# Prologue reordering on the Scalar and Vector engines: first layernorm pipelined by chunk, early Exp table load, per-buffer waits for the V stores

A Trainium2 kernel in raw Bass, reviewed for correctness before it was run.

## The reference

~~~python
import numpy as np
import jax
import jax.numpy as jnp
def _softmax(x, axis=-1):
    return jax.nn.softmax(x, axis=axis)
def _gelu(x):
    return jax.nn.gelu(x, approximate=True)
def _silu(x):
    return jax.nn.silu(x)
def _sigmoid(x):
    return jax.nn.sigmoid(x)
def _layernorm(x, axis=-1, eps=1e-05):
    m = jnp.mean(x, axis=axis, keepdims=True)
    v = jnp.var(x, axis=axis, keepdims=True)
    return (x - m) / jnp.sqrt(v + eps)
def _scatter_add(tgt, idx, src, axis=0):
    return tgt.at[idx].add(src)
def _segment_sum(src, seg, n):
    return jax.ops.segment_sum(src, seg, n)
kernel_name = 'mk_sandwich_d1_jaxref_r8_60c4e7'
def setup_inputs(seed: int=0):
    np.random.seed(seed)
    _w = jnp.asarray
    def _L0_attn_setup():
        import jax, jax.numpy as jnp
        import numpy as np
        N_HEADS = 16
        D_MODEL = 128
        D_HEAD = 64
        MAX_SEQ_LEN = 128
        def _pos_bias(rel_pos_bias, T):
            i = jnp.arange(T)[:, None]
            j = jnp.arange(T)[None, :]
            idx = jnp.clip(MAX_SEQ_LEN - 1 - (i - j), 0, MAX_SEQ_LEN - 1)
            bias = rel_pos_bias[:, idx]
            return jnp.where((j <= i)[None], bias, 0.0)
        key = jax.random.key(seed)
        ks = jax.random.split(key, 7)
        std = np.sqrt(2.0 / (D_MODEL + D_HEAD)).astype(np.float32)
        hd = N_HEADS * D_HEAD
        Wq = jax.random.normal(ks[0], (D_MODEL, hd), jnp.float32) * std
        Wk = jax.random.normal(ks[1], (D_MODEL, hd), jnp.float32) * std
        Wv = jax.random.normal(ks[2], (D_MODEL, hd), jnp.float32) * std
        Wo = jax.random.normal(ks[3], (hd, D_MODEL), jnp.float32) * (1.0 / np.sqrt(hd))
        bo = jnp.zeros((D_MODEL,), jnp.float32)
        rel_pos_bias = jax.random.normal(ks[4], (N_HEADS, MAX_SEQ_LEN), jnp.float32) * 0.02
        x = jax.random.normal(ks[5], (4, 128, D_MODEL), jnp.float32)
        return {'x': x, 'Wq': Wq, 'Wk': Wk, 'Wv': Wv, 'Wo': Wo, 'bo': bo, 'rel_pos_bias': rel_pos_bias}
    _L0_attn_in = _L0_attn_setup()
    def _L0_ffn_setup():
        import jax, jax.numpy as jnp
        import numpy as np
        import math
        N_EMBD = 128
        HIDDEN = 4 * N_EMBD
        N_EXPERTS = 8
        TOP_K = 2
        B, T = (4, 256)
        def new_gelu(x):
            c = math.sqrt(2.0 / math.pi)
            return 0.5 * x * (1.0 + jnp.tanh(c * (x + 0.044715 * x * x * x)))
        def _moe_forward(x, Wfc_s, bfc_s, Wproj_s, bproj_s, Wr, Wfc, bfc, Wproj, bproj):
            Bb, Tt, C = x.shape
            xf = x.reshape(Bb * Tt, C)
            N = Bb * Tt
            shared = new_gelu(xf @ Wfc_s + bfc_s) @ Wproj_s + bproj_s
            logits = xf @ Wr
            probs = jax.nn.softmax(logits, axis=-1)
            topk_p, topk_i = jax.lax.top_k(probs, TOP_K)
            topk_p = topk_p / jnp.sum(topk_p, axis=-1, keepdims=True)
            gate = jnp.zeros((N, N_EXPERTS), dtype=xf.dtype)
            gate = gate.at[jnp.arange(N)[:, None], topk_i].add(topk_p)
            routed = jnp.zeros_like(xf)
            for e in range(N_EXPERTS):
                h = new_gelu(xf @ Wfc[e] + bfc[e]) @ Wproj[e] + bproj[e]
                routed = routed + h * gate[:, e:e + 1]
            return (shared + routed).reshape(Bb, Tt, C)
        key = jax.random.key(seed)
        ks = jax.random.split(key, 10)
        s = 0.02
        return {'x': jax.random.normal(ks[0], (B, T, N_EMBD), dtype=jnp.float32), 'Wfc_s': jax.random.normal(ks[1], (N_EMBD, HIDDEN), dtype=jnp.float32) * s, 'bfc_s': jnp.zeros((HIDDEN,), dtype=jnp.float32), 'Wproj_s': jax.random.normal(ks[2], (HIDDEN, N_EMBD), dtype=jnp.float32) * s, 'bproj_s': jnp.zeros((N_EMBD,), dtype=jnp.float32), 'Wr': jax.random.normal(ks[3], (N_EMBD, N_EXPERTS), dtype=jnp.float32) * s, 'Wfc': jax.random.normal(ks[4], (N_EXPERTS, N_EMBD, HIDDEN), dtype=jnp.float32) * s, 'bfc': jnp.zeros((N_EXPERTS, HIDDEN), dtype=jnp.float32), 'Wproj': jax.random.normal(ks[5], (N_EXPERTS, HIDDEN, N_EMBD), dtype=jnp.float32) * s, 'bproj': jnp.zeros((N_EXPERTS, N_EMBD), dtype=jnp.float32)}
    _L0_ffn_in = _L0_ffn_setup()
    _d = {'L0_attn_x': _L0_attn_in['x'], 'L0_attn_Wq': _L0_attn_in['Wq'], 'L0_attn_Wk': _L0_attn_in['Wk'], 'L0_attn_Wv': _L0_attn_in['Wv'], 'L0_attn_Wo': _L0_attn_in['Wo'], 'L0_attn_bo': _L0_attn_in['bo'], 'L0_attn_rel_pos_bias': _L0_attn_in['rel_pos_bias'], 'L0_ffn_Wfc_s': _L0_ffn_in['Wfc_s'], 'L0_ffn_bfc_s': _L0_ffn_in['bfc_s'], 'L0_ffn_Wproj_s': _L0_ffn_in['Wproj_s'], 'L0_ffn_bproj_s': _L0_ffn_in['bproj_s'], 'L0_ffn_Wr': _L0_ffn_in['Wr'], 'L0_ffn_Wfc': _L0_ffn_in['Wfc'], 'L0_ffn_bfc': _L0_ffn_in['bfc'], 'L0_ffn_Wproj': _L0_ffn_in['Wproj'], 'L0_ffn_bproj': _L0_ffn_in['bproj']}
    _x0 = _d['L0_attn_x']
    _d['L0_attn_x'] = jax.random.normal(jax.random.fold_in(jax.random.key(seed), 1), (2, 1024, 128), dtype=_x0.dtype)
    del _x0
    return _d
def reference(L0_attn_x, L0_attn_Wq, L0_attn_Wk, L0_attn_Wv, L0_attn_Wo, L0_attn_bo, L0_attn_rel_pos_bias, L0_ffn_Wfc_s, L0_ffn_bfc_s, L0_ffn_Wproj_s, L0_ffn_bproj_s, L0_ffn_Wr, L0_ffn_Wfc, L0_ffn_bfc, L0_ffn_Wproj, L0_ffn_bproj):
    def _L0_attn_ref(x, Wq, Wk, Wv, Wo, bo, rel_pos_bias):
        import jax, jax.numpy as jnp
        import numpy as np
        N_HEADS = 16
        D_MODEL = 128
        D_HEAD = 64
        MAX_SEQ_LEN = 128
        def _pos_bias(rel_pos_bias, T):
            i = jnp.arange(T)[:, None]
            j = jnp.arange(T)[None, :]
            idx = jnp.clip(MAX_SEQ_LEN - 1 - (i - j), 0, MAX_SEQ_LEN - 1)
            bias = rel_pos_bias[:, idx]
            return jnp.where((j <= i)[None], bias, 0.0)
        B, T, _ = x.shape
        H, dh = (N_HEADS, D_HEAD)
        q = (x @ Wq).reshape(B, T, H, dh).transpose(0, 2, 1, 3)
        k = (x @ Wk).reshape(B, T, H, dh).transpose(0, 2, 1, 3)
        v = (x @ Wv).reshape(B, T, H, dh).transpose(0, 2, 1, 3)
        logits = jnp.einsum('bhqd,bhkd->bhqk', q, k)
        i = jnp.arange(T)[:, None]
        j = jnp.arange(T)[None, :]
        causal = jnp.where(j > i, -jnp.inf, 0.0)
        logits = logits + causal[None, None] + _pos_bias(rel_pos_bias, T)[None]
        logits = logits / dh
        probs = jax.nn.softmax(logits, axis=-1)
        out = jnp.einsum('bhqk,bhkd->bhqd', probs, v)
        out = out.transpose(0, 2, 1, 3).reshape(B, T, H * dh)
        return out @ Wo + bo
    def _L0_ffn_ref(x, Wfc_s, bfc_s, Wproj_s, bproj_s, Wr, Wfc, bfc, Wproj, bproj):
        import jax, jax.numpy as jnp
        import numpy as np
        import math
        N_EMBD = 128
        HIDDEN = 4 * N_EMBD
        N_EXPERTS = 8
        TOP_K = 2
        B, T = (4, 256)
        def new_gelu(x):
            c = math.sqrt(2.0 / math.pi)
            return 0.5 * x * (1.0 + jnp.tanh(c * (x + 0.044715 * x * x * x)))
        def _moe_forward(x, Wfc_s, bfc_s, Wproj_s, bproj_s, Wr, Wfc, bfc, Wproj, bproj):
            Bb, Tt, C = x.shape
            xf = x.reshape(Bb * Tt, C)
            N = Bb * Tt
            shared = new_gelu(xf @ Wfc_s + bfc_s) @ Wproj_s + bproj_s
            logits = xf @ Wr
            probs = jax.nn.softmax(logits, axis=-1)
            topk_p, topk_i = jax.lax.top_k(probs, TOP_K)
            topk_p = topk_p / jnp.sum(topk_p, axis=-1, keepdims=True)
            gate = jnp.zeros((N, N_EXPERTS), dtype=xf.dtype)
            gate = gate.at[jnp.arange(N)[:, None], topk_i].add(topk_p)
            routed = jnp.zeros_like(xf)
            for e in range(N_EXPERTS):
                h = new_gelu(xf @ Wfc[e] + bfc[e]) @ Wproj[e] + bproj[e]
                routed = routed + h * gate[:, e:e + 1]
            return (shared + routed).reshape(Bb, Tt, C)
        return _moe_forward(x, Wfc_s, bfc_s, Wproj_s, bproj_s, Wr, Wfc, bfc, Wproj, bproj)
    x = L0_attn_x
    x = x + _layernorm(_L0_attn_ref(_layernorm(x, axis=-1), L0_attn_Wq, L0_attn_Wk, L0_attn_Wv, L0_attn_Wo, L0_attn_bo, L0_attn_rel_pos_bias), axis=-1)
    x = x + _layernorm(_L0_ffn_ref(_layernorm(x, axis=-1), L0_ffn_Wfc_s, L0_ffn_bfc_s, L0_ffn_Wproj_s, L0_ffn_bproj_s, L0_ffn_Wr, L0_ffn_Wfc, L0_ffn_bfc, L0_ffn_Wproj, L0_ffn_bproj), axis=-1)
    return x
_drawn_inputs = setup_inputs
def setup_inputs(seed=0):
    import zlib
    import numpy as np
    out = dict(_drawn_inputs(seed))
    spreads = {'L0_attn_bo': (0.0, 0.1),
     'L0_ffn_bfc_s': (0.0, 0.1),
     'L0_ffn_bproj_s': (0.0, 0.1),
     'L0_ffn_bfc': (0.0, 0.1),
     'L0_ffn_bproj': (0.0, 0.1)}
    factors = {'L0_attn_rel_pos_bias': 48.251}
    for name, (base, spread) in spreads.items():
        noise = np.random.default_rng([zlib.crc32(name.encode()), seed]).standard_normal(out[name].shape)
        drawn = base * np.exp(spread * noise) if base else spread * noise
        out[name] = jnp.asarray(drawn.astype(out[name].dtype))
    for name, factor in factors.items():
        out[name] = (out[name] * factor).astype(out[name].dtype)
    return out
~~~

## The kernel before

This version passed the check below.

Parts that the change does not touch are left out, as marked.

~~~python
from contextlib import ExitStack
import concourse.bass as bass
from concourse import mybir
def transformer_block(
    nc: bass.Bass,
    x: bass.AP,
    Wq: bass.AP,
    Wk: bass.AP,
    Wv: bass.AP,
    Wo: bass.AP,
    bo: bass.AP,
    rel_pos_bias: bass.AP,
    Wfc_s: bass.AP,
    bfc_s: bass.AP,
    Wproj_s: bass.AP,
    bproj_s: bass.AP,
    Wr: bass.AP,
    Wfc: bass.AP,
    bfc: bass.AP,
    Wproj: bass.AP,
    bproj: bass.AP,
    out: bass.AP,
):
    f32 = mybir.dt.float32
    f32r = mybir.dt.float32r
    ALU = mybir.AluOpType
    ACT = mybir.ActivationFunctionType
    AX = mybir.AxisListType.X
    P = 128
    B, T, D = x.shape
    H, R = rel_pos_bias.shape
    HD = Wq.shape[1]
    DH = HD // H
    NB = B * T // P
    QB = T // P
    GELU_EARLY = 1
    AQ = 2
    AO = 2
    DI = 2
    DS = 2
    DQ = 2
    PF = 0
    SPO = 0
    HI_BY_ACT = 3
    S = B * QB
    CH = 4
    W = CH * P
    NC = QB // CH
    E = Wr.shape[1]
    NE = E + 1
    HID = Wfc_s.shape[1]
    HB = HID // P
    NCH = NB // CH
    EPS = 1e-5
    MASKED = 1e30
    SCALE = -1.0 / DH
    assert (P, D, R, DH, B, NC) == (128, 128, 128, 64, 2, 2)
    LAG_PE = 2
    LAG_ACT = 2
    LAG_DVE = 2
    GROUPS = [1 if i < CH else 2 for i in range(QB)]
    G_UNIT = sum(GROUPS)
    G_HEAD = B * G_UNIT
    def group_of(s, g):
        return (s // QB) * G_UNIT + sum(GROUPS[: s % QB]) + g
    PV_SLOT = {}
    WO_SLOT = {}
    PV0 = [7, 8, 9, 9]
    PV1 = [11, 11, 11, 11, 13, 13, 13, 13]
    WO = [11, 15]
    QK = [0, 1]
# ... lines 72 to 76 left out
    QK_SLOT = {QK[0]: (0, 1, 0), QK[1]: (0, 1, 1), QB + QK[0]: (1, 0, 0), QB + QK[1]: (1, 0, 1)}
    TAIL = max(WO_SLOT) + 1
    NORMS = ([(0, CH * c) for c in range(NCH)] + [(n, QB * b) for b in range(B) for n in (1, 2)]
             + [(3, CH * c) for c in range(NCH)])
    norms_to = lambda n, lo: NORMS.index((n, lo)) + 1
    SHARED_USE = sorted([(s, "qk", n, b, half) for s, (n, b, half) in QK_SLOT.items()]
                        + [(s % S, "wo", -(s // S), b, c) for s, (b, c) in WO_SLOT.items()])
    assert len({u[0] for u in SHARED_USE}) == len(SHARED_USE)
    N_TURN = H * 2 * P // W
    v_dram = nc.dram_tensor("v_scratch", (B * T, HD), f32, kind="Internal").ap()
    gate_dram = nc.dram_tensor("gate_scratch", (E, B * T), f32, kind="Internal").ap()
    bias_dram = nc.dram_tensor("bias_scratch", (H, 3 * P), f32, kind="Internal").ap()
    ctx = ExitStack()
    with ctx:
        def sb(name, shape, dt=f32):
            return ctx.enter_context(nc.sbuf_tensor(name, shape, dt))
        def pb(name, shape):
            return ctx.enter_context(nc.psum_tensor(name, shape, f32))
        def sem(name):
            return ctx.enter_context(nc.semaphore(name))
# ... lines 97 to 127 left out
        var_eps = sb("var_eps", [P, NB])
        std = sb("std", [P, NB])
        newton = sb("newton", [P, NB])
        rstd = sb("rstd", [P, NB])
        wv_hi = pT_hi[1][:, 0:2, :].rearrange("p a b -> p (a b)")
        wv_lo = pT_lo[1][:, 0:2, :].rearrange("p a b -> p (a b)")
# ... lines 134 to 201 left out
        v_evac_dve = sem("v_evac_dve")
        v_stored = [sem(f"v_stored{r}") for r in range(4)]
        zeros_ready = sem("zeros_ready")
        wqk_hi_done = sem("wqk_hi_done")
# ... lines 206 to 260 left out
        def _(sp):
# ... lines 262 to 272 left out
            def store_v(t):
                sp.wait_ge(v_evac_act, t + 1)
                sp.wait_ge(v_evac_dve, t + 1)
                sp.dma_start(v_dram[t * P:(t + 1) * P, :], probs[t % 4][:]).then_inc(v_stored[t % 4], 16)
            def load_v(h, b):
                src = bass.AP(v_dram.tensor, h * DH + b * T * HD, [[HD, P], [P * HD, QB], [1, DH]])
# ... lines 279 to 287 left out
            def head(h, last=False):
                if not (isinstance(h, int) and h == 0):
                    sp.wait_ge(v_ready, h * B)
                if SPO:
# ... lines 292 to 303 left out
            for r in range(4):
                sp.wait_ge(v_stored[r], 16 * (NB // 4))
            load_v(0, 0)
            head(0)
# ... lines 308 to 321 left out
            def load_gates(e, i):
                if not (isinstance(e, int) and e <= 2):
                    sp.wait_ge(gated_ready, (e - 1) * NCH)
                sp.dma_start(gate_rows[i], bass.AP(gate_dram.tensor, (e - 1) * (B * T), [[0, P], [1, B * T]]))\
# ... lines 326 to 344 left out
        def _(pool):
# ... lines 346 to 363 left out
                pool.sem_inc(pool_passed, 1)
                pool.tensor_copy(bias_b[b][:], bias_all[:, h, :]).then_inc(bias_ready, 1)
            def zero_pads():
                for c in range(NC):
                    for part in (pT_hi, pT_lo):
                        zero = part[c][:, CH * c + CH - 1, (CH - 2) * P:(CH - 1) * P]
                        pool.tensor_scalar(zero, ident[:], 0.0, None, ALU.mult).then_inc(zeros_ready, 1)
            def split_v(h, b):
                n = h * B + b
                pool.wait_ge(v_loaded[b], h * 16 + 16)
                pool.sem_inc(pool_passed, 1)
                pool.tensor_copy(v_hl[b][:, :, 0:DH], v_raw[b][:]).then_inc(v_hi_done, 1)
                pool.wait_ge(v_hi_done, n + 1)
                pool.tensor_tensor(v_hl[b][:, :, DH:2 * DH], v_raw[b][:], v_hl[b][:, :, 0:DH],
                                   ALU.subtract).then_inc(v_ready, 1)
            def add_head(h, b, c):
                n = h * (B * NC) + b * NC + c
                pool.wait_ge(wo_scaled, n + 1)
                if not (isinstance(n, int) and n == 0):
                    pool.wait_ge(acc_added, n)
                blocks = slice(QB * b + CH * c, QB * b + CH * (c + 1))
                pool.tensor_tensor(acc[:, blocks, :], acc[:, blocks, :],
                                   head_out[c][:].rearrange("p (t d) -> p t d", d=D), ALU.add)\
                    .then_inc(acc_added, 1)
            def slot(h, s, carried, last):
                if carried and s + S in WO_SLOT:
                    add_head(h - 1, *WO_SLOT[s + S])
                if s in WO_SLOT:
                    add_head(h, *WO_SLOT[s])
                if s == 1:
                    if carried:
                        pool.wait_ge(min_ready, h * S)
                    take_bias(h, 1)
                if s == 5:
                    pool.wait_ge(qk_psum, h * (2 * B) + 2 * B)
                    if not last:
                        split_wqk(h + 1)
                    if carried:
                        pool.wait_ge(oT_psum, h * (B * NC))
                    split_v(h, 1)
                if s == QB and not last:
                    pool.wait_ge(min_ready, h * S + QB)
                    take_bias(h + 1, 0)
                if s == QB + 5 and not last:
                    pool.wait_ge(oT_psum, h * (B * NC) + NC)
                    split_v(h + 1, 0)
            pool.wait_ge(wqk_loaded, 32)
            pool.wait_ge(wqk_scaled, 1)
            split_wqk(0)
            pool.wait_ge(wv_hi_done, 1)
            pool.tensor_tensor(wv_lo, wv[:], wv_hi, ALU.subtract).then_inc(wv_split, 1)
            zero_pads()
            pool.dma_start(acc[:], bass.AP(bo.tensor, 0, [[0, P], [0, NB], [1, D]])).then_inc(acc_started, 16)
            pool.dma_start(wr[:], Wr).then_inc(small_loaded, 16)
            for first_row, biases in ((0, bfc_s.rearrange("(k p) -> k p", p=P)),
                                      (HB, bfc.rearrange("e (k p) -> (e k) p", p=P)),
                                      (NE * HB, bproj_s.rearrange("(a n) -> a n", a=1)),
                                      (NE * HB + 1, bproj)):
                pool.dma_start(layer_bias[first_row:first_row + biases.shape[0], :], biases)\
                    .then_inc(small_loaded, 16)
            pool.wait_ge(bias_turned, N_TURN)
            take_bias(0, 0)
            pool.wait_ge(acc_started, 16)
            split_v(0, 0)
            for s in range(S):
                slot(0, s, False, False)
            with pool.Fori(1, H - 1) as h:
                for s in range(S):
                    slot(h, s, True, False)
            for s in range(S):
                slot(H - 1, s, True, True)
            def split_wfc(e, i):
                pool.wait_ge(moe_w_loaded[i], (e - i) * 16 + 32)
                if not (isinstance(e, int) and e < 2):
                    pool.wait_ge(fc_psum, (e - 1) * (NCH * HB))
                pool.sem_inc(pool_passed, 1)
                pool.tensor_copy(wfc_hi[i], wfc_raw[i][:]).then_inc(wfc_hi_done, 1)
                pool.wait_ge(wfc_hi_done, e + 1)
                pool.tensor_tensor(wfc_lo[i], wfc_raw[i][:], wfc_hi[i], ALU.subtract).then_inc(wfc_ready, 1)
            def split_wproj(e, i):
                if not (isinstance(e, int) and e < 2):
                    pool.wait_ge(moe_psum, (e - 1) * NCH)
                pool.sem_inc(pool_passed, 1)
                pool.tensor_copy(wproj_hi[i], wproj_raw[i][:]).then_inc(wproj_hi_done, 1)
                pool.wait_ge(wproj_hi_done, e + 1)
                pool.tensor_tensor(wproj_lo[i], wproj_raw[i][:], wproj_hi[i], ALU.subtract).then_inc(wproj_ready, 1)
            def add_expert(e, c):
                pool.wait_ge(gated_ready, e * NCH + c + 1)
                if not (isinstance(e, int) and e == 1):
                    pool.wait_ge(moe_added, (e - 2) * NCH + c + 1)
                cols = slice(c * W, (c + 1) * W)
                pool.sem_inc(pool_passed, 1)
                pool.tensor_tensor(acc_T[:, cols], acc_T[:, cols], gated[c % 2][:], ALU.add).then_inc(moe_added, 1)
            def expert(e, i):
                split_wfc(e + 1, i)
                add_expert(e, 0)
                split_wproj(e + 1, i)
                for c in range(1, NCH):
                    add_expert(e, c)
            pool.wait_ge(small_loaded, 16 * 5)
            then_wait(pool.tensor_copy(wr_hi, wr[:]))
            pool.tensor_tensor(wr_lo, wr[:], wr_hi, ALU.subtract).then_inc(wr_ready, 1)
            for s in range(S, TAIL):
                if s in WO_SLOT:
                    if WO_SLOT[s] == (B - 1, NC - 1):
                        pool.wait_ge(oT_psum, H * B * NC - 1)
                        split_wfc(0, 0)
                    add_head(H - 1, *WO_SLOT[s])
            split_wproj(0, 0)
            split_wfc(1, 1)
            split_wproj(1, 1)
            expert(1, 0)
            with pool.Fori(2, NE - 2, 2) as e:
                expert(e, 1)
                expert(e + 1, 0)
            for c in range(NCH):
                add_expert(NE - 1, c)
        @block.scalar
        def _(act):
            act.dma_start(rel[:], rel_pos_bias).then_inc(rel_loaded, 16)
            act.dma_start(wqk[:, :, 0:DH], Wq.rearrange("p (h d) -> p h d", h=H)).then_inc(wqk_loaded, 16)
            act.dma_start(wqk[:, :, DH:2 * DH], Wk.rearrange("p (h d) -> p h d", h=H)).then_inc(wqk_loaded, 16)
            act.dma_start(wv[:], Wv).then_inc(wv_loaded, 16)
            def root(n, lo, hi):
                act.wait_ge(var_ready, norms_to(n, lo))
                act.activation(std[:, lo:hi], var_eps[:, lo:hi], ACT.Sqrt).then_inc(std_ready, 1)
            def nT_evac(n, c):
                act.wait_ge(nT_psum, n * NCH + c + 1)
                act.activation(nT_hi[:, c * W:(c + 1) * W], trans_ps[c % 2][:], ACT.Copy)\
                   .then_inc(nT_hi_ready, 1)
            def split_qk_hi(h, b, half):
                act.wait_ge(qk_psum, h * (2 * B) + 2 * b + half + 1)
                if not (isinstance(h, int) and h == 0):
                    act.wait_ge(scores_ready, h * S + QB * b + QB - S)
                act.activation(k_hl[b][:, 0, half * W:(half + 1) * W], shared_ps[:], ACT.Copy).then_inc(qk_hi, 1)
            root(0, CH * 0, CH * 1)
            root(0, CH * 1, CH * 2)
            act.wait_ge(wqk_loaded, 32)
            act.activation(wqk[:, :, 0:DH], wqk[:, :, 0:DH], ACT.Copy, scale=SCALE).then_inc(wqk_scaled, 1)
            root(0, CH * 2, CH * 3)
            root(0, CH * 3, CH * 4)
            act.wait_ge(wv_loaded, 16)
            act.activation(wv_hi, wv[:], ACT.Copy).then_inc(wv_hi_done, 1)
            nT_evac(0, 0)
            nT_evac(0, 1)
            split_qk_hi(0, 0, 0)
            nT_evac(0, 2)
            split_qk_hi(0, 0, 1)
            nT_evac(0, 3)
            bias_flat = bias_all[:].rearrange("p h c -> p (h c)")
            for t in range(NB):
                act.wait_ge(v_psum, 2 * t + 1)
                if t >= 4:
                    act.wait_ge(v_stored[t % 4], 16 * (t // 4))
                act.activation(probs[t % 4][:, 0:W], banks[(2 * t) % 4], ACT.Copy).then_inc(v_evac_act, 1)
                n = t - (NB - N_TURN)
                if n >= 0:
                    act.wait_ge(bias_turn_psum, n + 1)
                    act.activation(bias_flat[:, n * W:(n + 1) * W], trans_ps[n % 2][:], ACT.Copy)\
                       .then_inc(bias_turned, 1)
            for r in range(4):
                act.wait_ge(v_stored[r], 16 * (NB // 4))
            def exp(h, s):
                n = P * (s % QB + 1)
                act.wait_ge(min_ready, h * S + s + 1)
                act.activation(probs[s % 4][:, 0:n], scores_of(s % QB)[:, 0:n], ACT.Exp,
                               bias=row_min[:, s:s + 1], scale=-1.0,
                               accum_out=row_sum[:, s:s + 1]).then_inc(probs_ready, 1)
            def split_hi(h, s):
                b, i = divmod(s, QB)
                c, q = divmod(i, CH)
                u = h * (B * NC) + b * NC + c
                if q == 0 and not (isinstance(u, int) and u < NC):
                    act.wait_ge(oT_psum, u - (NC - 1))
                for g in range(GROUPS[i]):
                    k = group_of(s, g)
                    m = min(CH, i + 1 - CH * g)
                    act.wait_ge(pT_psum, h * G_HEAD + k + 1)
                    act.activation(pT_hi[c][:, CH * g:CH * g + m, q * P:(q + 1) * P],
                                   trans_ps[k % 2][:, 0:m * P].rearrange("p (m q) -> p m q", q=P),
                                   ACT.Copy).then_inc(pT_hi_ready, 1)
            def copy_oT(h, b, c, j0, j1):
                if j1 < CH * (c + 1):
                    return
                act.wait_ge(oT_psum, h * (B * NC) + b * NC + c + 1)
                act.activation(oT[c][:], out_ps[:], ACT.Copy).then_inc(oT_ready, 1)
            def slot(h, s, carried, last):
                def aux(pos):
                    if AO == pos:
                        if s in PV_SLOT:
                            copy_oT(h, *PV_SLOT[s])
                        if carried and s + S in PV_SLOT:
                            copy_oT(h - 1, *PV_SLOT[s + S])
                    if AQ == pos and s in QK_SLOT:
                        nxt, b, half = QK_SLOT[s]
                        if not (nxt and last):
                            split_qk_hi(h + nxt, b, half)
                aux(0)
                if s >= LAG_ACT:
                    split_hi(h, s - LAG_ACT)
                elif carried:
                    split_hi(h - 1, s - LAG_ACT + S)
                aux(1)
                exp(h, s)
                aux(2)
            for s in range(S):
                slot(0, s, False, False)
            with act.Fori(1, H - 1) as h:
                for s in range(S):
                    slot(h, s, True, False)
            for s in range(S):
                slot(H - 1, s, True, True)
            def normalise_moe_in(b):
                act.wait_ge(offset_ready, b + 1)
                for t in range(QB * b, QB * (b + 1)):
                    act.activation(normed[:, t, :], x_sb[:, t, :], ACT.Identity, bias=offset[:, t:t + 1],
                                   scale=rstd[:, t:t + 1]).then_inc(moe_in_ready, 1)
            for s in range(S, TAIL):
                if s - LAG_ACT < S:
                    split_hi(H - 1, s - LAG_ACT)
                if s in PV_SLOT:
                    if s == max(PV_SLOT):
                        root(1, 0, QB)
                    copy_oT(H - 1, *PV_SLOT[s])
            root(2, 0, QB)
            normalise_moe_in(0)
            for c in range(NC):
                nT_evac(1, c)
            root(1, QB, NB)
            def hidden_units(e, c):
                def high(k):
                    act.wait_ge(hidden_ready, e * (NCH * HB) + c * HB + k + 1)
                    if k == 0 and not (isinstance(e, int) and e == 0 and c < 2):
                        act.wait_ge(moe_psum, e * NCH + c - 1)
                    act.sem_inc(act_passed, 1)
                    act.activation(hidden_hi[c % 2][k], hidden[c % 2][k], ACT.Copy).then_inc(hidden_hi_act, 1)
                for k in range(HB):
                    act.wait_ge(fc_psum, e * (NCH * HB) + c * HB + k + 1)
                    if not (isinstance(e, int) and e == 0 and c < 2):
                        act.wait_ge(hidden_lo_ready, e * (NCH * HB) + (c - 2) * HB + k + 1)
                    act.sem_inc(act_passed, 1)
                    act.activation(hidden[c % 2][k], banks[k], ACT.Gelu_apprx_tanh,
                                   bias=layer_bias_T[:, bass.ds(e * HB + k, 1)]).then_inc(hidden_ready, 1)
                    if 0 < k <= HI_BY_ACT:
                        high(k - 1)
            act.wait_ge(layer_bias_psum, 1)
            act.activation(layer_bias_T[:], shared_ps[:, 0:NE * HB + NE], ACT.Copy).then_inc(layer_bias_ready, 1)
            act.wait_ge(layer_bias_ready, 1)
            if GELU_EARLY:
                hidden_units(0, 0)
            root(2, QB, NB)
            normalise_moe_in(1)
            if not GELU_EARLY:
                hidden_units(0, 0)
            hidden_units(0, 1)
            for c in range(NC, NCH):
                nT_evac(1, c)
            act.wait_ge(logit_ready, 1)
            act.activation(rank[:], logit[:], ACT.Exp).then_inc(exp_ready, 1)
            hidden_units(0, 2)
            hidden_units(0, 3)
            with act.Fori(1, NE) as e:
                for c in range(NCH):
                    hidden_units(e, c)
            for c in range(NCH):
                root(3, CH * c, CH * (c + 1))
        @block.vector
        def _(dve):
            own = [0]
            def then_wait(ins):
                own[0] += 1
                ins.then_inc(dve_done, 1)
                dve.wait_ge(dve_done, own[0])
            dve.memset(bias_line[:, 0:P], 0.0)
            then_wait(dve.memset(bias_line[:, 2 * P:3 * P], MASKED))
            dve.wait_ge(rel_loaded, 16)
            then_wait(dve.tensor_scalar(bias_line[:, P:2 * P], rel[:], rel[:, 0:1], SCALE,
                                        ALU.subtract, ALU.mult))
            def moments(src, lo, hi, first=0):
                for t in range(lo, hi):
                    last = dve.bn_stats(stats[:, t, :], src[:, t - first, :])
                then_wait(last)
                for t in range(lo, hi):
                    last = dve.bn_aggr(mv[:, t, :], stats[:, t, :])
                then_wait(last)
                dve.tensor_scalar(var_eps[:, lo:hi], mv[:, lo:hi, 1], EPS, None, ALU.add).then_inc(var_ready, 1)
            def inverse_std(n, lo, hi):
                r, v, t = rstd[:, lo:hi], var_eps[:, lo:hi], newton[:, lo:hi]
                dve.wait_ge(std_ready, norms_to(n, lo))
                then_wait(dve.reciprocal(r, std[:, lo:hi]))
                then_wait(dve.tensor_tensor(t, r, r, ALU.mult))
                then_wait(dve.scalar_tensor_tensor(out=t, in0=t, scalar=-0.5, in1=v, op0=ALU.mult, op1=ALU.mult))
                then_wait(dve.scalar_tensor_tensor(out=r, in0=t, scalar=1.5, in1=r, op0=ALU.add, op1=ALU.mult))
            def normalise(dst, src, lo, hi, first=0):
                for t in range(lo, hi):
                    last = dve.tensor_scalar(dst[:, t, :], src[:, t - first, :], mv[:, t, 0:1], rstd[:, t:t + 1],
                                             ALU.subtract, ALU.mult)
                return last
            def nT_evac(n, c):
                dve.wait_ge(nT_hi_ready, n * NCH + c + 1)
                dve.tensor_tensor(nT_lo[:, c * W:(c + 1) * W], trans_ps[c % 2][:],
                                  nT_hi[:, c * W:(c + 1) * W], ALU.subtract).then_inc(nT_ready, 1)
            def split_qk_lo(h, b, half):
                cols = slice(half * W, (half + 1) * W)
                dve.wait_ge(qk_hi, h * (2 * B) + 2 * b + half + 1)
                dve.tensor_tensor(k_hl[b][:, 1, cols], shared_ps[:], k_hl[b][:, 0, cols],
                                  ALU.subtract).then_inc(qk_lo, 1)
            for c in range(NCH):
                dve.wait_ge(x_loaded[c], 16)
                moments(x_sb, CH * c, CH * (c + 1))
            for c in range(NCH):
                inverse_std(0, CH * c, CH * (c + 1))
                normalise(normed, x_sb, CH * c, CH * (c + 1)).then_inc(normed_ready, 1)
                if c:
                    nT_evac(0, c - 1)
                if c >= 2:
                    split_qk_lo(0, 0, c - 2)
            nT_evac(0, NCH - 1)
            for t in range(NB):
                dve.wait_ge(v_psum, 2 * t + 2)
                if t >= 4:
                    dve.wait_ge(v_stored[t % 4], 16 * (t // 4))
                dve.tensor_copy(probs[t % 4][:, W:2 * W], banks[(2 * t + 1) % 4]).then_inc(v_evac_dve, 1)
            def row_minimum(h, s):
                b, i = divmod(s, QB)
                ps = scores_of(i)
                n, near = P * (i + 1), min(2 * P, P * (i + 1))
                dve.wait_ge(scores_ready, h * S + s + 1)
                if i == 0:
                    dve.wait_ge(bias_ready, h * B + b + 1)
                start = 3e38
                if i >= 2:
                    dve.tensor_reduce(far_min[:, s:s + 1], ps[:, 0:n - near], AX, ALU.min)\
                       .then_inc(far_ready, 1)
                    dve.wait_ge(far_ready, h * (B * (QB - 2)) + b * (QB - 2) + i - 1)
                    start = far_min[:, s:s + 1]
                dve.sem_inc(dve_passed, 1)
                dve.tensor_tensor_reduce(out=ps[:, n - near:n], in0=ps[:, n - near:n],
                                         in1=bias_b[b][:, 2 * P - near:2 * P], scale=1.0, scalar=start,
                                         op0=ALU.add, op1=ALU.min,
                                         accum_out=row_min[:, s:s + 1]).then_inc(min_ready, 1)
            def split_lo(h, s):
                b, i = divmod(s, QB)
                c, q = divmod(i, CH)
                for g in range(GROUPS[i]):
                    k = group_of(s, g)
                    m = min(CH, i + 1 - CH * g)
                    dst = (slice(None), slice(CH * g, CH * g + m), slice(q * P, (q + 1) * P))
                    dve.wait_ge(pT_hi_ready, h * G_HEAD + k + 1)
                    dve.tensor_tensor(pT_lo[c][dst], trans_ps[k % 2][:, 0:m * P].rearrange("p (m q) -> p m q", q=P),
                                      pT_hi[c][dst], ALU.subtract).then_inc(pT_ready, 1)
            def invert_sums(h, b, c, j0, j1):
                if j0 > 0:
                    return
                s = QB * b + CH * c
                dve.wait_ge(probs_ready, h * S + s + CH)
                dve.reciprocal(row_inv[:, s:s + CH], row_sum[:, s:s + CH]).then_inc(inv_ready, 1)
            def scale_head(h, b, c):
                n = h * (B * NC) + b * NC + c
                dve.wait_ge(wo_psum, n + 1)
                dve.wait_ge(inv_ready, n + 1)
                if not (isinstance(n, int) and n < NC):
                    dve.wait_ge(acc_added, n - (NC - 1))
                blocks = slice(QB * b + CH * c, QB * b + CH * (c + 1))
                dve.tensor_tensor(head_out[c][:].rearrange("p (t d) -> p t d", d=D),
                                  shared_ps[:].rearrange("p (t d) -> p t d", d=D),
                                  row_inv[:, blocks].unsqueeze(2).broadcast_to([P, CH, D]),
                                  ALU.mult).then_inc(wo_scaled, 1)
            def slot(h, s, carried, last):
                def aux(pos):
                    if DI == pos:
                        if s in PV_SLOT:
                            invert_sums(h, *PV_SLOT[s])
                        if carried and s + S in PV_SLOT:
                            invert_sums(h - 1, *PV_SLOT[s + S])
                    if DS == pos:
                        if s in WO_SLOT:
                            scale_head(h, *WO_SLOT[s])
                        if carried and s + S in WO_SLOT:
                            scale_head(h - 1, *WO_SLOT[s + S])
                    if DQ == pos and s in QK_SLOT:
                        nxt, b, half = QK_SLOT[s]
                        if not (nxt and last):
                            split_qk_lo(h + nxt, b, half)
                aux(0)
                row_minimum(h, s)
                aux(1)
                if s >= LAG_DVE:
                    split_lo(h, s - LAG_DVE)
                elif carried:
                    split_lo(h - 1, s - LAG_DVE + S)
                aux(2)
            for s in range(S):
                slot(0, s, False, False)
            with dve.Fori(1, H - 1) as h:
                for s in range(S):
                    slot(h, s, True, False)
            for s in range(S):
                slot(H - 1, s, True, True)
            def add_normed(b):
                lo, hi = QB * b, QB * (b + 1)
                inverse_std(1, lo, hi)
                dve.tensor_tensor(shift[:, lo:hi], mv[:, lo:hi, 0], rstd[:, lo:hi], ALU.mult)
                for t in range(lo, hi):
                    last = dve.scalar_tensor_tensor(out=x_sb[:, t, :], in0=acc[:, t, :],
                                                    scalar=rstd[:, t:t + 1], in1=x_sb[:, t, :],
                                                    op0=ALU.mult, op1=ALU.add)
                then_wait(last)
                moments(x_sb, lo, hi)
            def moe_in_scale(b):
                lo, hi = QB * b, QB * (b + 1)
                inverse_std(2, lo, hi)
                dve.scalar_tensor_tensor(out=offset[:, lo:hi], in0=mv[:, lo:hi, 0], scalar=-1.0,
                                         in1=rstd[:, lo:hi], op0=ALU.mult, op1=ALU.mult).then_inc(offset_ready, 1)
            for s in range(S, TAIL):
                if s - LAG_DVE < S:
                    split_lo(H - 1, s - LAG_DVE)
                if s in PV_SLOT:
                    invert_sums(H - 1, *PV_SLOT[s])
                if s == S + LAG_DVE - 1:
                    dve.wait_ge(acc_added, (H - 1) * B * NC + NC)
                    moments(acc, 0, QB)
                if s in WO_SLOT:
                    if s == max(WO_SLOT):
                        add_normed(0)
                    scale_head(H - 1, *WO_SLOT[s])
            moe_in_scale(0)
            dve.wait_ge(acc_added, H * B * NC)
            moments(acc, QB, NB)
            for c in range(NC):
                nT_evac(1, c)
            add_normed(1)
            moe_in_scale(1)
            def split_hidden(e, c):
                for k in range(HB):
                    raw, hi, lo = (a[c % 2][k] for a in (hidden, hidden_hi, hidden_lo))
                    if k == 0 and not (isinstance(e, int) and e == 0 and c < 2):
                        dve.wait_ge(moe_psum, e * NCH + c - 1)
                    if k < HI_BY_ACT:
                        dve.wait_ge(hidden_hi_act, (e * NCH + c) * HI_BY_ACT + k + 1)
                    else:
                        dve.wait_ge(hidden_ready, e * (NCH * HB) + c * HB + k + 1)
                        dve.sem_inc(dve_passed, 1)
                        dve.tensor_copy(hi, raw).then_inc(hidden_hi_dve, 1)
                        dve.wait_ge(hidden_hi_dve, (e * NCH + c) * (HB - HI_BY_ACT) + k - HI_BY_ACT + 1)
                    dve.sem_inc(dve_passed, 1)
                    dve.tensor_tensor(lo, raw, hi, ALU.subtract).then_inc(hidden_lo_ready, 1)
            def gate_expert(e, c, i):
                cols = slice(c * W, (c + 1) * W)
                bias = layer_bias_T[:, bass.ds(NE * HB + e, 1)]
                dve.wait_ge(moe_psum, e * NCH + c + 1)
                if isinstance(e, int) and e == 0:
                    dve.tensor_scalar(acc_T[:, cols], trans_ps[c % 2][:], bias, None, ALU.add)\
                       .then_inc(gated_ready, 1)
                    return
                if c == 0:
                    dve.wait_ge(gates_loaded[i], (e + i) * 8)
                if not (isinstance(e, int) and e == 1 and c < 2):
                    dve.wait_ge(moe_added, (e - 1) * NCH + c - 1)
                dve.sem_inc(dve_passed, 1)
# ... lines 824 to 828 left out
            for c in range(NC, NCH):
                nT_evac(1, c)
            split_hidden(0, 1)
            for k in range(E):
# ... lines 833 to 907 left out
        def _(pe):
# ... lines 909 to 955 left out
            def wait_shared(h, s, last):
                uses = [u for u in SHARED_USE if u[0] < s and not (isinstance(h, int) and h == 0 and u[2] < 0)
                        and not (last and u[2] > 0)]
                if isinstance(h, int) and h == 0 and not uses:
                    pe.wait_ge(qk_lo, NC)
                    return
# ... lines 962 to 967 left out
            def scores(h, s):
                b, i = divmod(s, QB)
                if i == 0:
                    pe.wait_ge(k_copied[b], h * 16 + 16)
                if not (isinstance(h, int) and h == 0 and s < CH):
                    pe.wait_ge(probs_ready, h * S + s - i + scores_before(i))
                q = q_hl[b][:, i * P:(i + 1) * P]
# ... lines 975 to 982 left out
            def transpose_probs(h, s, g):
                i = s % QB
                k = group_of(s, g)
                if g == 0:
                    pe.wait_ge(probs_ready, h * S + s + 1)
                if not (isinstance(h, int) and h == 0 and k < 2):
                    pe.wait_ge(pT_ready, h * G_HEAD + k - 1)
                for j in range(CH * g, min(CH * (g + 1), i + 1)):
# ... lines 991 to 993 left out
            def values(h, b, c, j0, j1):
                u = h * (B * NC) + b * NC + c
                nk = CH * (c + 1)
                if j0 == 0:
                    pe.wait_ge(pT_ready, h * G_HEAD + group_of(QB * b + CH * c + CH - 1, c) + 1)
                    if c == 0:
                        pe.wait_ge(v_ready, h * B + b + 1)
                    if isinstance(u, int) and u == 0:
                        pe.wait_ge(zeros_ready, 2 * NC)
                    else:
# ... lines 1004 to 1019 left out
            def fillers(h, s, last):
                first = isinstance(h, int) and h == 0
                pieces = []
                for n, at in ((h - 1, s + S), (h, s)):
# ... lines 1024 to 1080 left out
            def hidden_units(e, c, i):
                for k in range(HB):
                    if not (isinstance(e, int) and e == 0 and c == 0):
                        pe.wait_ge(hidden_ready, e * (NCH * HB) + (c - 1) * HB + k + 1)
                    ws, ts = slice(k * P, (k + 1) * P), slice(c * W, (c + 1) * W)
                    three(banks[k], wfc_hi[i][:, ws], wfc_lo[i][:, ws], nT_hi[:, ts], nT_lo[:, ts])\
                        .then_inc(fc_psum, 1)
            def second_layer(e, c, i):
                pe.wait_ge(hidden_lo_ready, e * (NCH * HB) + c * HB + HB)
                if c == 0:
                    pe.wait_ge(wproj_ready, e + 1)
                if not (isinstance(e, int) and e == 0 and c < 2):
                    pe.wait_ge(gated_ready, e * NCH + c - 1)
                for k in range(HB):
# ... lines 1095 to 1156 left out
_INS = ["L0_attn_x", "L0_attn_Wq", "L0_attn_Wk", "L0_attn_Wv", "L0_attn_Wo", "L0_attn_bo",
        "L0_attn_rel_pos_bias", "L0_ffn_Wfc_s", "L0_ffn_bfc_s", "L0_ffn_Wproj_s", "L0_ffn_bproj_s",
        "L0_ffn_Wr", "L0_ffn_Wfc", "L0_ffn_bfc", "L0_ffn_Wproj", "L0_ffn_bproj"]
def kernel(**inputs):
# ... lines 1161 to 1166 left out
    for name in _INS:
        a = _np.ascontiguousarray(inputs[name])
        arrays[f"in_{name}"] = a
        args.append(nc.dram_tensor(f"in_{name}", a.shape, _mybir.dt.from_np(a.dtype), kind="ExternalInput").ap())
    shape = inputs["L0_attn_x"].shape
    args.append(nc.dram_tensor("out_0", shape, _mybir.dt.float32, kind="ExternalOutput").ap())
# ... lines 1173 to 1176 left out
~~~

## The change

The change shortens the start of the kernel. The Vector engine now takes each four-block chunk of `x` through moments, inverse deviation and normalisation as soon as that chunk is loaded. The Scalar engine interleaves its square roots with the transposed-activation evacuations and the weight scaling to match. A small Exp on `std` brings the Exp table in before attention needs it, and the blanket wait for the V stores becomes one wait per probability buffer, at that buffer's first use.

~~~diff
--- before.py
+++ after.py
@@ -495,22 +495,23 @@
                 act.wait_ge(qk_psum, h * (2 * B) + 2 * b + half + 1)
                 if not (isinstance(h, int) and h == 0):
                     act.wait_ge(scores_ready, h * S + QB * b + QB - S)
                 act.activation(k_hl[b][:, 0, half * W:(half + 1) * W], shared_ps[:], ACT.Copy).then_inc(qk_hi, 1)
-            root(0, CH * 0, CH * 1)
-            root(0, CH * 1, CH * 2)
+            root(0, 0, CH)
+            root(0, CH, 2 * CH)
+            nT_evac(0, 0)
             act.wait_ge(wqk_loaded, 32)
             act.activation(wqk[:, :, 0:DH], wqk[:, :, 0:DH], ACT.Copy, scale=SCALE).then_inc(wqk_scaled, 1)
-            root(0, CH * 2, CH * 3)
-            root(0, CH * 3, CH * 4)
+            root(0, 2 * CH, 3 * CH)
+            nT_evac(0, 1)
             act.wait_ge(wv_loaded, 16)
             act.activation(wv_hi, wv[:], ACT.Copy).then_inc(wv_hi_done, 1)
-            nT_evac(0, 0)
-            nT_evac(0, 1)
+            root(0, 3 * CH, 4 * CH)
             split_qk_hi(0, 0, 0)
             nT_evac(0, 2)
             split_qk_hi(0, 0, 1)
             nT_evac(0, 3)
+            act.activation(std[:], rstd[:], ACT.Exp)
             bias_flat = bias_all[:].rearrange("p h c -> p (h c)")
             for t in range(NB):
                 act.wait_ge(v_psum, 2 * t + 1)
                 if t >= 4:
@@ -520,12 +521,12 @@
                 if n >= 0:
                     act.wait_ge(bias_turn_psum, n + 1)
                     act.activation(bias_flat[:, n * W:(n + 1) * W], trans_ps[n % 2][:], ACT.Copy)\
                        .then_inc(bias_turned, 1)
-            for r in range(4):
-                act.wait_ge(v_stored[r], 16 * (NB // 4))
             def exp(h, s):
                 n = P * (s % QB + 1)
+                if isinstance(h, int) and h == 0 and s < 4:
+                    act.wait_ge(v_stored[s], 16 * (NB // 4))
                 act.wait_ge(min_ready, h * S + s + 1)
                 act.activation(probs[s % 4][:, 0:n], scores_of(s % QB)[:, 0:n], ACT.Exp,
                                bias=row_min[:, s:s + 1], scale=-1.0,
                                accum_out=row_sum[:, s:s + 1]).then_inc(probs_ready, 1)
@@ -670,9 +671,8 @@
                                   ALU.subtract).then_inc(qk_lo, 1)
             for c in range(NCH):
                 dve.wait_ge(x_loaded[c], 16)
                 moments(x_sb, CH * c, CH * (c + 1))
-            for c in range(NCH):
                 inverse_std(0, CH * c, CH * (c + 1))
                 normalise(normed, x_sb, CH * c, CH * (c + 1)).then_inc(normed_ready, 1)
                 if c:
                     nT_evac(0, c - 1)
~~~

## The check

The check is the build for the chip, then a run in the instruction-level simulator with its race detector on. The run must end, and the outputs must be finite and agree with the reference within bounds. The ways it can end:

A. it passes
B. a data race: two accesses to the same memory (SBUF, PSUM or DRAM) that nothing orders, a PSUM bank conflict among them
C. a semaphore race: a wait that different increments can meet, or an increment or clear that is not ordered with a wait and can change what the wait sees
D. deadlock or hang: instructions wait on each other for ever, whether the build finds the cycle, the simulator stops, or the run times out
E. NaN or inf turns up in an output or on the way
F. wrong values: finite, but they differ from the reference by more than the check allows
G. a read of memory that was never written or still holds another tile's data, or an access out of bounds
H. the build refuses the kernel: no space, an operand or instruction that the hardware rules do not allow, or a check of the builder such as low-precision accumulation
I. the chip stops the program with an error

## The review, before the run

Constants: B=2, T=1024, so NB=16, CH=4, NCH=4. `NORMS` starts (0,0), (0,4), (0,8), (0,12), so `norms_to(0, CH*c)` is c+1. The pass-0 `root` calls therefore wait for `var_ready` at 1, 2, 3 and 4, and `inverse_std` waits for `std_ready` at the same values.

**Scalar against Vector in the prologue (highest risk).** Each engine runs its own stream in order, and only semaphores join the streams (the Trainium skill, "Trainium Architecture — The Big Picture").

The Vector loop is now fused. One trip does moments (`var_ready`+1), `inverse_std`, `normalise`, `nT_evac(0, c - 1)` if c, and `split_qk_lo(0, 0, c - 2)` if c >= 2. The last call lies outside the diff and still stands inside the loop.

- Trip 0: `var_ready`=1. Scalar `root(0, 0, CH)` gives `std_ready`=1, and Vector gives `normed_ready`=1. This closes.
- Trip 1: `var_ready`=2. `root(0, CH, 2 * CH)` gives `std_ready`=2, and `normed_ready`=2 follows. Vector then waits for `nT_hi_ready`>=1, which Scalar's early `nT_evac(0, 0)` supplies. This closes.
- Trip 2: `var_ready`=3. Scalar scales `wqk`, then `root(0, 2 * CH, 3 * CH)` gives `std_ready`=3. Vector normalises and waits for `nT_hi_ready`>=2, which Scalar's `nT_evac(0, 1)` supplies. Vector then enters `split_qk_lo(0, 0, 0)`, whose wait is `dve.wait_ge(qk_hi, 1)`.
- Scalar, after `nT_evac(0, 1)`, writes `wv_hi` and reaches `root(0, 3 * CH, 4 * CH)`. That begins with `act.wait_ge(var_ready, 4)`.

The fourth `var_ready` increment comes from `moments` in Vector trip 3, behind the `qk_hi` wait. The only producer of `qk_hi` is `split_qk_hi`, and its first call stands after that fourth `root` in Scalar's stream. Vector holds at `qk_hi`>=1 with the count at 0. Scalar holds at `var_ready`>=4 with the count at 3.

No other visible code raises either semaphore, and the remaining `moments` calls come later in the Vector stream. The Tensor engine cannot help, because `qk_psum` is only an input to `split_qk_hi`.

The old order avoided this cycle. All four `moments` calls ran in a loop of their own, so `var_ready` reached 4 before any wait on `qk_hi`. Scalar also issued all four roots first. Fusing the Vector loop while the fourth root stays ahead of `split_qk_hi(0, 0, 0)` closes the cycle.

**Other changed places.**
- Moment buffers: `stats`, `mv`, `var_eps`, `std` and `rstd` use disjoint columns per chunk. `then_wait` covers the Vector read-after-write steps, and `own` follows program order. Safe.
- `inverse_std` reads `var_eps` after `std_ready`, which Scalar raises only after `var_ready`. Safe.
- `nT_evac` keeps the order c=0..3 on both engines, so the `nT_hi_ready` counts still match. The `trans_ps` alternation is the same.
- `wqk_scaled` now follows `nT_evac(0, 0)`, which needs only chunk 0 transposed. Pool's `split_wqk(0)` is later but not blocked.
- `act.activation(std[:], rstd[:], ACT.Exp)` follows `nT_evac(0, 3)`, whose `nT_psum`>=4 follows from all four normalisations. `rstd` is then fully written and the old `std` fully consumed. The values are finite and later roots overwrite them. It would be safe if reached.
- Moved V-store waits: `exp(0, s)` for s<4 waits `v_stored[s]`>=64. Each semaphore gets four stores of 16, and `probs[s % 4]` is that same buffer. Safe.
- No new shape, dtype or allocation appears, so a build refusal is unlikely.

**Least trusted place:** the order of `root(0, 3 * CH, 4 * CH)` before `split_qk_hi(0, 0, 0)` against the fused Vector loop. The run stops there before attention, with no output stored.

Chances: A 2%, B 1%, C 1%, D 94%, E 0.5%, F 0.5%, G 0.5%, H 0.4%, I 0.1%.

Forecast: D.

## The result

The version deadlocked.

~~~text
DeadlockException: Deadlock detected!
simulate(): machine quiescent with 28 timeline(s) still parked — deadlock:
  core 0 I-1571: parked on SemWait { wait: SyncWait { sync_type: semaphore, id: 146, ant_name: Some("qk_hi"), wait_mode: sem_ge_imm, wait_value: Some(1), wait_reg: None }, receive_overhead_ns: 7 }
  core 0 I-1573: parked on DeviceAcquire { device: Engine { engine: DVE, component: WAIT_STAGE }, role: OTHER, parts: DeviceParts { mask: 65535, mode: 0 } }
  core 0 I-1574: parked on DeviceAcquire { device: Engine { engine: DVE, component: WAIT_STAGE }, role: OTHER, parts: DeviceParts { mask: 65535, mode: 0 } }
  core 0 I-1575: parked on DeviceAcquire { device: Engine { engine: DVE, component: WAIT_STAGE }, role: OTHER, parts: DeviceParts { mask: 65535, mode: 0 } }
  core 0 I-1576: parked on DeviceAcquire { device: Engine { engine: DVE, component: WAIT_STAGE }, role: OTHER, parts: DeviceParts { mask: 65535, mode: 0 } }
  core 0 I-1578: parked on DeviceAcquire { device: Engine { engine: DVE, component: WAIT_STAGE }, role: OTHER, parts: DeviceParts { mask: 65535, mode: 0 } }
  core 0 I-1579: parked on DeviceAcquire { device: Engine { engine: DVE, component: WAIT_STAGE }, role: OTHER, parts: DeviceParts { mask: 65535, mode: 0 } }
  core 0 I-1580: parked on DeviceAcquire { device: Engine { engine: DVE, component: WAIT_STAGE }, role: OTHER, parts: DeviceParts { mask: 65535, mode: 0 } }
  core 0 I-1581: parked on DeviceAcquire { device: Engine { engine: DVE, component: WAIT_STAGE }, role: OTHER, parts: DeviceParts { mask: 65535, mode: 0 } }
  core 0 I-1589: parked on DeviceAcquire { device: Engine { engine: DVE, component: ISSUE_QUEUE }, role: OTHER, parts: DeviceParts { mask: 65535, mode: 0 } }
  core 0 I-288: parked on SemWait { wait: SyncWait { sync_type: semaphore, id: 115, ant_name: Some("bias_turned"), wait_mode: sem_ge_imm, wait_value: Some(8), wait_reg: None }, receive_overhead_ns: 8 }
  core 0 I-3171: parked on SemWait { wait: SyncWait { sync_type: semaphore, id: 124, ant_name: Some("normed_ready"), wait_mode: sem_ge_imm, wait_value: Some(4), wait_reg: None }, receive_overhead_ns: 12 }
  core 0 I-5199: parked on DeviceAcquire { device: Engine { engine: Activation, component: WAIT_STAGE }, role: OTHER, parts: DeviceParts { mask: 65535, mode: 0 } }
  core 0 I-63: parked on SemWait { wait: SyncWait { sync_type: semaphore, id: 147, ant_name: Some("qk_lo"), wait_mode: sem_ge_imm, wait_value: Some(2), wait_reg: None }, receive_overhead_ns: 0 }
  core 0 I-656: parked on SemWait { wai
~~~

## The repair

A later version passed the same check. Against the failing version:

~~~diff
--- before.py
+++ after.py
@@ -670,20 +670,20 @@
                 dve.tensor_tensor(k_hl[b][:, 1, cols], shared_ps[:], k_hl[b][:, 0, cols],
                                   ALU.subtract).then_inc(qk_lo, 1)
             for c in range(NCH):
                 dve.wait_ge(x_loaded[c], 16)
                 moments(x_sb, CH * c, CH * (c + 1))
                 inverse_std(0, CH * c, CH * (c + 1))
                 normalise(normed, x_sb, CH * c, CH * (c + 1)).then_inc(normed_ready, 1)
                 if c:
                     nT_evac(0, c - 1)
-                if c >= 2:
-                    split_qk_lo(0, 0, c - 2)
+            for half in range(2):
+                split_qk_lo(0, 0, half)
             nT_evac(0, NCH - 1)
             for t in range(NB):
                 dve.wait_ge(v_psum, 2 * t + 2)
                 if t >= 4:
                     dve.wait_ge(v_stored[t % 4], 16 * (t // 4))
                 dve.tensor_copy(probs[t % 4][:, W:2 * W], banks[(2 * t + 1) % 4]).then_inc(v_evac_dve, 1)
             def row_minimum(h, s):
                 b, i = divmod(s, QB)
                 ps = scores_of(i)
~~~

## Why

**The two streams in code order.** The cycle lies between Vector and Scalar, in the first layernorm.

Vector runs one fused loop, `for c in range(NCH)`, with NCH = 4. In trip c=2 its order is:
- `moments`, `inverse_std` and `normalise` for chunk 2
- `nT_evac(0, c - 1)`
- the lines that the change did not edit, `if c >= 2:` and `split_qk_lo(0, 0, c - 2)`, whose first act is a wait for `qk_hi` >= 1

Only after that does trip c=3 start. Its `moments` gives the fourth `var_ready`.

Scalar's order is:
- `nT_evac(0, 1)`
- the `wv_hi` copy
- `root(0, 3 * CH, 4 * CH)`, which begins with `act.wait_ge(var_ready, norms_to(n, lo))`; `norms_to(0, 12)` is 4
- `split_qk_hi(0, 0, 0)`, the first code that raises `qk_hi`

**Who waits for whom.** Vector stops at `qk_hi` >= 1 with `var_ready` at 3. Scalar stops at `var_ready` >= 4 with `qk_hi` at 0. Each holds the other's increment behind its own wait.

**The tool's message.**
- I-1571 is parked on `qk_hi` with `wait_value: Some(1)`. This is Vector's half of the cycle. The other DVE entries are queued behind it.
- `normed_ready` >= 4 is downstream: the fourth `normalise` is also in trip c=3.
- `bias_turned` >= 8 is Pool's wait for `N_TURN` = 16·2·128/512 = 8. Scalar raises `bias_turned` only in the V loop that it never reached.
- `qk_lo` >= 2 needs both `split_qk_lo` calls.

**Which edit did it.** Before the change, all four `moments` calls ran in a loop of their own, so `var_ready` was 4 before any wait on `qk_hi`. Fusing the loops put chunk 3's moments behind that wait. By the code, the new Scalar order with the old two Vector loops closes no cycle (not run). The fused loop with the old Scalar order would stop sooner: Vector would wait for `nT_hi_ready` >= 1 while Scalar waited for `var_ready` >= 3 (not run). The Scalar reorder therefore supports the fusion, but it was carried through for the `nT_evac` calls and not for `split_qk_hi`.

**The repair.** It deletes the `split_qk_lo` call and its `if` from the fused loop, and runs `for half in range(2):` after it. Every line of that diff serves the cure.

Trip c=3 now reaches `moments` with no wait on `qk_hi` before it, so `var_ready` becomes 4. The fourth root runs, then `split_qk_hi(0, 0, 0)`, then Scalar's `nT_evac(0, 2)`. Vector's trip c=3 can finish, and its two splits find their `qk_hi` counts. No wait was weakened, so this is a cure and not a silenced check. The price is that half 0 in `shared_ps` is drained later, after chunk 3 is normalised.

The early Exp, the moved `v_stored` waits and the reordered roots stand unchanged in the passing version. The first two have no part in the cycle, and the root order closes it only together with the early wait on `qk_hi`.

Moving `split_qk_hi(0, 0, 0)` ahead of the fourth root should also work (not run). The version before the change got its first `qk_psum` with only three chunks normalised, because Vector waited on `qk_hi` before the fourth.

**Not settled.** The printed text breaks off before any wait on `var_ready`, so Scalar's half is read from the code. The only Activation entry shown, I-5199, names a wait stage and no semaphore. Which engines hold I-3171 and I-63 depends on lines left out.

## On a chip

Yes. The two waits are part of the program and neither can ever be met, so the core would hang until the execute times out. This rests on the code and on the Trainium skill, "Debugging Trainium Hangs", which lists unsatisfiable semaphore waits as a cause of kernel-level hangs; no chip run is shown.

## The review in hindsight

The review was right in letter and cause. The deciding step was to read past the diff: "The last call lies outside the diff and still stands inside the loop." It then followed both streams trip by trip until Vector stood at `qk_hi` >= 1 and Scalar at `var_ready` >= 4. The tool's I-1571 shows the Vector half exactly.

One remark is loose. In explaining why the old order was free of the cycle, it adds "Scalar also issued all four roots first." That is not what kept the old version safe. The separate `moments` loop was enough by itself, and the old root order under the fused loop would have stopped even earlier, at `nT_evac(0, 0)`. This does not touch the forecast.

## What to carry to other kernels

When two loops on one engine are fused, every wait in the second body moves ahead of the first body's later trips. List the increments those later trips give, and check that no other engine needs one of them before it can satisfy a wait that now comes earlier. Include calls inside the fused loop that the diff does not show, as `split_qk_lo` was here. If the other engine's stream is reordered to match, check each wait and increment pair; matching some of them is not enough.
